# A change to a kernel

A Trainium2 kernel in raw Bass. Each change is traced through the code before it is run; then its result is given, and at the end why.

## The inputs

From the reference program:

~~~python
kernel_name = 'mk_xattn_seq_d4_seqx_r8_687a22'
~~~

The reference program's inputs, by name, type and shape:

~~~text
x: float32 [4, 256, 256]
ctx_2048: float32 [4, 64, 256]
mask_BxS2_ik0: int32 [4, 64]
mask_BxS2_bf1: bool [4, 64]
L0_xattn_q_w: float32 [256, 256]
L0_xattn_q_b: float32 [256]
L0_xattn_kv_w: float32 [256, 512]
L0_xattn_kv_b: float32 [512]
L0_xattn_out_w: float32 [256, 256]
L0_xattn_out_b: float32 [256]
L0_xattn_postnorm_w: float32 [256]
L0_xattn_mlp_w1: float32 [256, 1024]
L0_xattn_mlp_b1: float32 [1024]
L0_xattn_mlp_w2: float32 [1024, 256]
L0_xattn_mlp_b2: float32 [256]
L1_xattn_ln1_scale: float32 [256]
L1_xattn_ln1_offset: float32 [256]
L1_xattn_wq1: float32 [256, 2048]
L1_xattn_bq1: float32 [2048]
L1_xattn_wk1: float32 [256, 2048]
L1_xattn_bk1: float32 [2048]
L1_xattn_wv1: float32 [256, 2048]
L1_xattn_bv1: float32 [2048]
L1_xattn_wo1: float32 [2048, 256]
L1_xattn_bo1: float32 [256]
L1_xattn_bias_k1: float32 [1, 1, 16, 128]
L1_xattn_bias_v1: float32 [1, 1, 16, 128]
L1_xattn_ln2_scale: float32 [256]
L1_xattn_ln2_offset: float32 [256]
L1_xattn_wq2: float32 [256, 2048]
L1_xattn_bq2: float32 [2048]
L1_xattn_wk2: float32 [256, 2048]
L1_xattn_bk2: float32 [2048]
L1_xattn_wv2: float32 [256, 2048]
L1_xattn_bv2: float32 [2048]
L1_xattn_wo2: float32 [2048, 256]
L1_xattn_bo2: float32 [256]
L1_xattn_bias_k2: float32 [1, 1, 16, 128]
L1_xattn_bias_v2: float32 [1, 1, 16, 128]
L1_xattn_ln_mlp_scale: float32 [256]
L1_xattn_ln_mlp_offset: float32 [256]
L1_xattn_w_fc1: float32 [256, 1024]
L1_xattn_b_fc1: float32 [1024]
L1_xattn_w_fc2: float32 [1024, 256]
L1_xattn_b_fc2: float32 [256]
L2_xattn_ln1_w: float32 [256]
L2_xattn_ln1_b: float32 [256]
L2_xattn_q_w: float32 [256, 256]
L2_xattn_q_b: float32 [256]
L2_xattn_k_w: float32 [256, 256]
L2_xattn_k_b: float32 [256]
L2_xattn_v_w: float32 [256, 256]
L2_xattn_v_b: float32 [256]
L2_xattn_cproj_w: float32 [256, 256]
L2_xattn_cproj_b: float32 [256]
L2_xattn_ln2_w: float32 [256]
L2_xattn_ln2_b: float32 [256]
L2_xattn_fc_w: float32 [256, 1024]
L2_xattn_fc_b: float32 [1024]
L2_xattn_proj_w: float32 [1024, 256]
L2_xattn_proj_b: float32 [256]
L3_xattn_ln1_scale: float32 [256]
L3_xattn_ln1_offset: float32 [256]
L3_xattn_wq1: float32 [256, 2048]
L3_xattn_bq1: float32 [2048]
L3_xattn_wk1: float32 [256, 2048]
L3_xattn_bk1: float32 [2048]
L3_xattn_wv1: float32 [256, 2048]
L3_xattn_bv1: float32 [2048]
L3_xattn_wo1: float32 [2048, 256]
L3_xattn_bo1: float32 [256]
L3_xattn_bias_k1: float32 [1, 1, 16, 128]
L3_xattn_bias_v1: float32 [1, 1, 16, 128]
L3_xattn_ln2_scale: float32 [256]
L3_xattn_ln2_offset: float32 [256]
L3_xattn_wq2: float32 [256, 2048]
L3_xattn_bq2: float32 [2048]
L3_xattn_wk2: float32 [256, 2048]
L3_xattn_bk2: float32 [2048]
L3_xattn_wv2: float32 [256, 2048]
L3_xattn_bv2: float32 [2048]
L3_xattn_wo2: float32 [2048, 256]
L3_xattn_bo2: float32 [256]
L3_xattn_bias_k2: float32 [1, 1, 16, 128]
L3_xattn_bias_v2: float32 [1, 1, 16, 128]
L3_xattn_ln_mlp_scale: float32 [256]
L3_xattn_ln_mlp_offset: float32 [256]
L3_xattn_w_fc1: float32 [256, 1024]
L3_xattn_b_fc1: float32 [1024]
L3_xattn_w_fc2: float32 [1024, 256]
L3_xattn_b_fc2: float32 [256]
~~~

## The kernel

This version passes the check below. Parts that the changes do not touch are left out, as marked.

~~~python
import numpy as np
from contextlib import ExitStack
import concourse.bass as bass
from concourse import mybir
F32 = mybir.dt.float32
F32R = mybir.dt.float32r
I32 = mybir.dt.int32
U8 = mybir.dt.uint8
ACT = mybir.ActivationFunctionType
ALU = mybir.AluOpType
AX = mybir.AxisListType
P = 128
D = 256
DH = D // P
B = 4
S = 256
C = 64
TOK = B * S
TILES = TOK // P
H = 16
PAIRS = H // 2
HD = 16
# ... lines 23 to 25 left out
KEYS0 = S + C
VO = HD + 1
MASKED = -1.0e30
# ... lines 29 to 33 left out
COLS = {}
def _col(name, n):
    COLS[name] = (sum(w for _, w in COLS.values()), n)
for _v in ("bk", "bv", "bias_k", "bias_v"):
    for _l, _i in ATTN:
        _col(f"{_l}_{_v}{_i}", H)
for _l in ("L1", "L3"):
    _col(f"{_l}_ln_mlp_scale", DH)
    _col(f"{_l}_ln_mlp_offset", DH)
# ... lines 43 to 50 stand in the diff
_col("L2_ln1_w", DH)
_col("L2_ln1_b", DH)
_col("L2_q_b", 4)
_col("L2_k_b", 4)
# ... lines 55 to 77 left out
def build(nc, t):
    ctx = ExitStack()
    with ctx:
        def sb(name, shape, dt=F32):
            return ctx.enter_context(nc.sbuf_tensor(name, shape, dt))
        def sem(name):
            return ctx.enter_context(nc.semaphore(name))
        x = sb("x", [P, TILES, D])
        ctxT = sb("ctxT", [P, 2, DH, B * C])
        cols = sb("cols", [P, NCOLS])
        brow = sb("brow", [P, len(ROWS), D])
# ... lines 89 to 96 stand in the diff
        mask0 = sb("mask0", [P, B * C], F32R)
        mask2 = sb("mask2", [1, B * C])
        def overlay(name, shape, dt):
            with nc.sbuf_tensor(name, shape, dt) as tile:
                return tile
        arena_r = overlay("arena_r", [P, 16384], F32R)
        arena = sb("arena", [P, 16384])
# ... lines 104 to 106 left out
        kinT = arena[:, 2048:4608].rearrange("p (d b n) -> p d b n", d=DH, b=B)
        w0 = arena[:, 4608:5632].rearrange("p (w d n) -> p w d n", w=2, d=DH)
        V0 = arena[:, 5632:10752].rearrange("p (b t r c) -> p b t r c", b=B, t=VT0, r=PAIRS)
        vw0 = arena[:, 10752:11264].rearrange("p (d r e c) -> p d r e c", d=DH, r=PAIRS, e=2)
# ... lines 111 to 122 stand in the diff
        VT = sb("VT", [P, 2, B * C])
        u = sb("u", [P, 2, D])
        vpart = sb("vpart", [P, 2, D])
        KC = arena[:, 9728:13824].rearrange("p (m b n) -> p m b n", m=4, b=B)
        VC = arena[:, 13824:14912].rearrange("p (b r e c) -> p b r e c", b=B, r=PAIRS, e=2)
        ctxD = arena[:, 14912:15936].rearrange("p (d b n) -> p d b n", d=DH, b=B)
        lnb = sb("lnb", [P, 2, 2, D + 1])
        kvd = sb("kvd", [P, 2, 4 * H])
        rho = sb("rho", [P, 2])
# ... lines 132 to 137 stand in the diff
        w1L = overlay("w1L", [P, DH, F], F32R)
        w1 = sb("w1", [P, DH, F])
        w2L = overlay("w2L", [P, FT, D], F32R)
# ... lines 141 to 163 left out
        qT2 = arena[:, 4096:5120].rearrange("p (k m n) -> p k m n", k=2, m=4)
        on = arena[:, 5120:5632].rearrange("p (k n) -> p k n", k=2)
        oT = sb("oT", [P, 2, DH, P])
        hid = arena[:, 0:4096].rearrange("p (k f n) -> p k f n", k=2, f=FT)
# ... lines 168 to 173 stand in the diff
        in_w0 = sem("in_w0")
        in_base = sem("in_base")
# ... lines 176 to 181 left out
        pool_set = sem("pool_set")
        consts_ready = sem("consts_ready")
        mask_ready = sem("mask_ready")
# ... lines 185 to 187 left out
        proj_act = sem("proj_act")
        proj_dve = sem("proj_dve")
# ... lines 190 to 201 stand in the diff
        o0_ready = sem("o0_ready")
        rinv0_ready = sem("rinv0_ready")
# ... lines 204 to 237 left out
        rows_done = sem("rows_done")
# ... lines 239 to 260 left out
        def col(name, i=0, n=1):
            at = COLS[name][0] + i
            return cols[:, at:at + n]
        PASSES = ((0, 0), (0, 1), (1, 0))
        HALF = H // 2 * C
        def up_slot(l, b, f):
            if l == 2 and b == 0:
                bank, half = ((2, 4, 5, 6)[f // 2], f % 2)
            else:
                bank, half = f // 2, f % 2
# ... lines 271 to 274 left out
        JOBS = [("kc", m) for m in range(4)] + [("vc", b) for b in range(B)]
        NJ = len(JOBS)
# ... lines 277 to 287 stand in the diff
        def _(sp):
# ... lines 289 to 295 stand in the diff
            sp.dma_start(arena[:, 10752:11264].rearrange("p (d n) -> p d n", d=DH), t["vw0"]).then_inc(in_vw0, 16)
            sp.dma_start(kinT[:, :, 1:B, :], t["kinT"][:, :, 1:B, :]).then_inc(in_kin, 16)
            sp.dma_start(ctxT[:, :, :, :], t["ctxT"]).then_inc(in_w0, 16)
            sp.dma_start(ow0, t["ow0"]).then_inc(in_w0, 16)
            sp.dma_start(x[:, :, :], t["x"]).then_inc(in_w0, 16)
            sp.dma_start(brow[:, :, :], t["brow"]).then_inc(in_w0, 16)
            def load_mlp(l):
                if l > 0:
                    sp.wait_ge(rows_done, rows_before(f"M{l - 1}") + B)
                sp.dma_start(w1[:, :, :], t["w1"][l]).then_inc(in_w1, 16)
                sp.dma_start(w2[:, :, :], t["w2"][l]).then_inc(in_w2, 16)
            def load_keys(a):
                if a >= 2:
                    sp.wait_ge(wq_ready, (a - 1) * H)
                sp.dma_start(lnb[:, a % 2, :, 0:D], t["lnb"][a]).then_inc(in_ln, 16)
                for h in range(H):
                    n = a * H + h
                    if n >= RING:
# ... lines 314 to 320 stand in the diff
            sp.wait_ge(vw_ps, 2 * H)
            sp.wait_ge(vpart_ready, 2 * H)
            sp.dma_start(wp2, t["wp2"]).then_inc(in_l2, 16)
            sp.dma_start(vw2, t["vw2"]).then_inc(in_l2, 16)
            sp.wait_ge(rows_done, rows_before("M1"))
            sp.dma_start(ctxD, t["ctxD"]).then_inc(in_l2, 16)
            load_mlp(2)
            sp.wait_ge(rows_done, rows_before("M2"))
# ... lines 329 to 331 left out
            for b in range(B):
                sp.wait_ge(rows_done, rows_before("M3") + b + 1)
                sp.dma_start(t["out"][b], x[:, 2 * b:2 * b + 2, :]).then_inc(stored, 16)
            sp.wait_ge(stored, 16 * B)
# ... lines 336 to 358 stand in the diff
                    n = a * H + h
                    k = n % 2
# ... lines 361 to 366 left out
                    g.tensor_tensor(u[:, k, :], ring[:, n % RING, 512:768], scale, ALU.mult).then_inc(u_ready, 1)
# ... lines 368 to 375 left out
            def split_weights(l, j):
                c, high = j // 2, j % 2 == 0
                part = slice(c % 2 * 512, c % 2 * 512 + 512)
# ... lines 379 to 397 left out
            for n in range(TILES * PAIRS):
                pool.wait_ge(rinv0_ready, n + 1)
# ... lines 400 to 405 stand in the diff
                    split_weights(0, (n - 24) // 2)
                if n in (53, 55):
# ... lines 408 to 429 left out
            def mlp_rows(l, name):
                for b in range(B):
# ... lines 432 to 437 left out
                    for pair in range(FT // 2):
                        two = slice(2 * pair, 2 * pair + 2)
                        pool.wait_ge(hid_ready, (l * B + b) * FT + 2 * pair + 2)
                        g.tensor_tensor(hidL[:, (b + 1) % 2, two, :], hid[:, (b + 1) % 2, two, :], hidH[:, b % 2, two, :].bitcast(F32),
                                        ALU.subtract).then_inc(hidL_ready, 1)
                    if l == 1 and b == 1:
                        pool.wait_ge(rows_done, rows_before("M1"))
                        g.memset(arena[:, 9728:14912], 0.0).then_inc(kc_step, 1)
                        pool.wait_ge(kc_step, 1)
                        g.memset(VC[0:C, :, :, 0, HD:VO], 1.0).then_inc(kc_clear, 1)
                        pool.wait_ge(kc_clear, 1)
                        g.memset(VC[C:P, :, :, 1, HD:VO], 1.0).then_inc(kc_clear, 1)
# ... lines 450 to 484 left out
        def _(pe):
            mm = nc.tensor.matmul
            def project():
                for n, (kind, i) in enumerate(JOBS):
# ... lines 489 to 491 left out
                    if kind == "kc":
# ... lines 493 to 495 left out
                        mm(o[:, 0:B * C], e16q[:, :], mask2[:, :], start=False, stop=True).then_inc(proj_ps, 1)
# ... lines 497 to 500 left out
            def turn_m(l, b):
# ... lines 502 to 505 left out
                for d in range(DH):
                    for u in range(2):
                        at = d * 256 + u * P
# ... lines 509 to 511 left out
            def up(l, b, fs):
# ... lines 513 to 517 left out
                for f in fs:
                    if b >= 1 and f % 2 == 0:
                        pe.wait_ge(hid_ready, (n - 1) * FT + f + 2)
                    block = slice(f * P, (f + 1) * P)
# ... lines 522 to 529 left out
            def down(l, b):
# ... lines 531 to 533 left out
                else:
                    pe.wait_ge(rows_done, rows_before(f"M{l}") + b)
                for u in range(2):
                    at = slice(u * P, (u + 1) * P)
                    for f in range(FT):
# ... lines 539 to 543 left out
                        last = mm(o, hidL[:, 1 - k, f, at], w2H[:, f, :], start=False, stop=(f == FT - 1))
                last.then_inc(f2_ps, 1)
            def attend0():
# ... lines 547 to 555 stand in the diff
                    o = v0_out(b, j)
                    if j < 2:
                        for v in range(2):
                            for d in range(DH):
                                at = C * j + v * P
                                last = mm(o[:, v * P:(v + 1) * P], kinT[:, d, b, at:at + P], vw0[:, d, :, j, :],
                                          start=(d == 0), stop=(d == 1))
                    else:
                        for d in range(DH):
# ... lines 565 to 600 stand in the diff
                        last = nc.tensor.transpose(ps[:, 4 + c // 4, (c % 4) * P:(c % 4 + 1) * P],
                                                   prob0[:, n % 4, c * P:(c + 1) * P], ident[:, :])
# ... lines 603 to 608 stand in the diff
                        for i in (n, n + 1):
                            b, r, u = step0(i)
                            at = slice(32 * (r % 4), 32 * (r % 4) + 32)
# ... lines 612 to 614 left out
                def output(g):
# ... lines 616 to 678 stand in the diff
                        pe.wait_ge(p0_ready, N - 1)
                        up(0, 0, range(0, 4))
                    elif i == N + 1:
                        pe.wait_ge(p0_ready, N)
# ... lines 683 to 708 left out
            def keys(a, seq):
                l, i = ATTN[a]
                def products(h):
# ... lines 712 to 723 left out
                    if h == 0:
                        pe.wait_ge(rows_done, rows_before(f"T{a}"))
# ... lines 726 to 738 left out
            def tokens(a, seq):
# ... lines 740 to 747 left out
                def scores(g):
# ... lines 749 to 753 left out
                    for half in range(2):
                        cols_of = slice(4 * half, 4 * half + 4)
# ... lines 756 to 770 left out
                def output(g):
                    n, k, b = base + g, g % 2, g // 2
                    pe.wait_ge(pT_act, n + 1)
                    if g == 0:
                        pe.wait_ge(crow_ready, a + 1)
                    else:
                        pe.wait_ge(rows_done, rows_before(f"T{a}") + g)
                    for c in range(PAIRS):
                        last = mm(ps[:, 6, 0:D], pT[:, k, c, :], VW[:, b, c, :], start=(c == 0), stop=(c == PAIRS - 1))
                    last.then_inc(o_ps, 1)
# ... lines 781 to 807 left out
            def attend2(seq):
# ... lines 809 to 837 left out
                def values(g):
                    n, k, b = base + g, g % 2, g // 2
                    pe.wait_ge(pT_act, n + 1)
                    for r in range(PAIRS):
                        at = 256 + r % 4 * 2 * VO
# ... lines 843 to 845 left out
                def output(g):
                    pe.wait_ge(oT_ready, g + 1)
                    for d in range(DH):
                        last = mm(ps[:, 3, 256:512], oT[:, g % 2, d, :], vw2[:, 1, d, :], start=(d == 0), stop=(d == 1))
                    last.then_inc(o_ps, 1)
# ... lines 851 to 897 left out
            def mlp(l):
                base = l * B
                for i in range(1, B + 1):
                    if i == 1 and l == 2:
                        up(l, i, range(0, 6))
                        pe.wait_ge(rows_done, rows_before(f"M{l}"))
# ... lines 904 to 910 left out
                    if i == 1:
                        pe.wait_ge(rows_done, rows_before(f"M{l}"))
                    down(l, i - 1)
            pe.wait_ge(in_base, 32)
# ... lines 915 to 928 left out
        def job_out(eng, copy, n):
            kind, i = JOBS[n]
            o = ps[:, n % 7, :]
            if kind == "kc":
                c = COLS["L2_k_b"][0] + i
                for j in range(4):
                    at = slice(32 * j, 32 * j + 32)
# ... lines 936 to 942 left out
        def _(act):
            a_ = nc.scalar.activation
            def copy(out, in_, bias):
# ... lines 946 to 960 stand in the diff
                if j < 2:
                    last = a_(V0[:, b, 3 * j:3 * j + 2, :, HD * j:HD * j + HD],
                              o.rearrange("p (t r c) -> p t r c", t=2, r=PAIRS), ACT.Copy)
                else:
# ... lines 965 to 979 stand in the diff
                    act.wait_ge(rinv0_ready, n - 1)
                if n >= 4:
                    act.wait_ge(t0_ps, n - 3)
                for e in range(2):
                    last = a_(prob0[:, n % 4, e * KEYS0:(e + 1) * KEYS0], ps[:, 2 * (n % 2) + e, 0:KEYS0], ACT.Exp,
                              bias=nb[:, n % 2, e:e + 1], scale=-1.0, accum_out=sm[:, n % 2, e:e + 1])
                last.then_inc(p0_ready, 1)
            def values0(half):
# ... lines 988 to 991 left out
                a_(oT0[:, b % 2, :, d, :], ps[:, 6, 0:2 * P].rearrange("p (u n) -> p u n", u=2), ACT.Identity,
                   bias=col("L0_v_b", d)).then_inc(o0_ready, 1)
# ... lines 994 to 999 left out
            MLP = (("L0_postnorm_w", "zero", "L0_mlp_b1", ACT.Gelu_apprx_tanh),
# ... lines 1001 to 1012 left out
            def gelus(l, b, fs):
                n = l * B + b
                _, _, bias, gelu = MLP[l]
                for f in fs:
                    if f % 2 == 0:
                        act.wait_ge(f1_ps, n * FT + f + 2)
                    a_(hidH[:, b % 2, f, :], up_slot(l, b, f), gelu, bias=col(bias, f))
                    a_(hid[:, (b + 1) % 2, f, :], up_slot(l, b, f), gelu, bias=col(bias, f)).then_inc(hid_ready, 1)
# ... lines 1021 to 1055 stand in the diff
                    gelus(0, 0, range(0, 4))
                    turned_m(0, 1)
                elif i == N + 2:
# ... lines 1059 to 1061 left out
            def plus_one(n, bank=7):
                act.wait_ge(zT_ps, n + 1)
                a_(hT[:, n % 2, :, 0:P], ps[:, bank, 0:D].rearrange("p (d n) -> p d n", d=DH), ACT.Identity,
                   bias=ones[:, 0:1]).then_inc(h_ready, 1)
# ... lines 1066 to 1077 left out
            def keys(a, seq):
# ... lines 1079 to 1081 left out
                for step in range(H + 1):
                    n = a * H + step
                    k = n % 2
                    if step < H:
# ... lines 1086 to 1088 left out
                        a_(KT[:, k, 0, :], ps[:, k, 0:B * C], ACT.Identity, bias=kvd[:, 0, n:n + 1]).then_inc(k_ready, 1)
                        if n >= 2:
                            act.wait_ge(vw_ps, n - 1)
                        a_(VT[:, k, :], ps[:, k, 256:512], ACT.Identity, bias=kvd[:, 1, n:n + 1]).then_inc(v_ready, 1)
# ... lines 1093 to 1096 left out
                    if step >= 1:
# ... lines 1098 to 1101 left out
                        a_(A[:, :, :, h // 2, slots, :].rearrange("p d g s k -> p (d g) s k"),
                           ps[:, 2 + k, :].rearrange("p (dg s k) -> p dg s k", dg=4, s=2), ACT.Copy).then_inc(a_act, 1)
                        act.wait_ge(vw_ps, n + 1)
                        a_(VW[C:P, 1 - h % 2:B:2, h // 2, :], ps[C:P, 4 + k, :].rearrange("p (g n) -> p g n", g=2),
                           ACT.Copy).then_inc(vw_act, 1)
# ... lines 1107 to 1185 left out
        def _(dve):
# ... lines 1187 to 1191 left out
                dve.wait_ge(dve_step, steps[0])
            def copy(out, in_, bias):
# ... lines 1194 to 1221 stand in the diff
                    dve.wait_ge(p0_ready, n - 1)
                j = 2 * (n % 2)
                v.tensor_reduce(nb[:, n % 2, :], ps[:, j:j + 2, 0:KEYS0], AX.X, ALU.min).then_inc(nb_ready, 1)
# ... lines 1225 to 1234 left out
                    dve.wait_ge(w0_pool, n - 1)
                v.reciprocal(rinv[:, k, 0:2], sm[:, k, 0:2]).then_inc(rinv0_ready, 1)
# ... lines 1237 to 1243 stand in the diff
                    link(v.tensor_tensor_reduce(sq[:, 0:D], src, src, 1.0 / D, 0.0, ALU.mult, ALU.add, mv[:, k, u, 1:2]))
                else:
                    link(v.bn_stats(stat[:, k, u, :], src))
                    link(v.bn_aggr(mv[:, k, u, :], stat[:, k, u, :]))
                return v.tensor_scalar(var[:, k, u:u + 1], mv[:, k, u, 1:2], 1e-6 if rms else 1e-5, None, ALU.add)
# ... lines 1249 to 1272 left out
            N = TILES * PAIRS
            for i in range(N + 3):
                step, b = i % 16, i // 16
                if step in (5, 7) and 1 <= b < B:
                    rows0(2 * (b - 1) + (0 if step == 5 else 1))
                if i < N:
# ... lines 1279 to 1290 stand in the diff
                    dve.wait_ge(rows_done, 2)
                    mlp_spread(0, 0)
                elif i == 52:
                    dve.wait_ge(rows_done, 4)
# ... lines 1295 to 1319 left out
            def mlp(l):
                base = l * B
                def add(b):
                    dve.wait_ge(f2_ps, base + b + 1)
                    dve.wait_ge(xb_ready, TILES * XB_AT[f"M{l}"] + 2 * b + 2)
                    v.tensor_tensor(x[:, 2 * b:2 * b + 2, :], ps[:, 5:7, 0:D], x[:, 2 * b:2 * b + 2, :], ALU.add)\
                        .then_inc(rows_done, 1)
                mlp_split(l, 1)
                for b in range(B):
                    if b == 0:
                        dve.wait_ge(rows_done, rows_before(f"M{l}"))
# ... lines 1331 to 1337 left out
                if l == 1:
                    dve.wait_ge(zmT_ps, base + B)
                    dve.wait_ge(rows_done, rows_before("M1") + B // 2 + 1)
# ... lines 1341 to 1373 left out
            def tokens(a, seq):
                base = seq * TILES
                def softmax(g):
# ... lines 1377 to 1380 left out
                    part = [slice(0, H // 2), slice(H // 2, H)]
# ... lines 1382 to 1434 left out
            def attend2(seq):
# ... lines 1436 to 1446 left out
                def values(g):
# ... lines 1448 to 1452 left out
                    v.tensor_tensor(on[:, k, :].rearrange("p (q h c) -> p q h c", q=2, h=PAIRS), o[:, :, :, 0:HD],
                                    rk.unsqueeze(3).broadcast_to([P, 2, PAIRS, HD]), ALU.mult).then_inc(on_ready, 1)
                tile_z("L2", base + 2, 2)
                queries(0)
                for i in range(TILES + 3):
# ... lines 1458 to 1471 left out
                    if i >= 3:
# ... lines 1473 to 1475 left out
                        v.tensor_tensor(x[:, g, :], ps[:, 3, 256:512], x[:, g, :], ALU.add).then_inc(rows_done, 1)
# ... lines 1477 to 1482 left out
                    if i == TILES - 3:
                        dve.wait_ge(rows_done, rows_before("L2") + 2)
                        mlp_spread(2, 0)
                    elif i == TILES - 2:
                        mlp_z(2, 0)
                        dve.wait_ge(rows_done, rows_before("L2") + 4)
# ... lines 1489 to 1507 left out
def _halves(w):
    return np.ascontiguousarray(np.asarray(w).reshape(-1, P, w.shape[-1]).transpose(1, 0, 2))
def _padded(w):
# ... lines 1511 to 1524 stand in the diff
    out[:, HD] = row16
    return out.reshape(4, P).T
def _layout(i):
# ... lines 1528 to 1532 left out
    kinT = _halves(np.ascontiguousarray(kin.reshape(B * KEYS0, D).T)).reshape(P, DH, B, KEYS0)
    cT = np.ascontiguousarray(i["ctx_2048"].reshape(B * C, D).T)
    cTs = np.ascontiguousarray(cT.reshape(D, 2, 2, C)[:, :, ::-1].reshape(D, B * C))
    cD = np.repeat(cT.reshape(D, B, 1, C), 2, axis=2).reshape(D, B * 2 * C)
    cols = np.zeros((P, NCOLS), f)
# ... lines 1538 to 1549 stand in the diff
        elif name == "L2_q_b":
            v = _padded_bias(i[name], 1.0)
        elif name == "L2_k_b":
# ... lines 1553 to 1565 left out
    return {
# ... lines 1567 to 1569 left out
        "x": np.ascontiguousarray(i["x"].reshape(TILES, P, D).transpose(1, 0, 2)),
        "cols": cols,
        "mask_i": i["mask_BxS2_ik0"].reshape(1, B * C),
# ... lines 1573 to 1579 stand in the diff
        "vw2": np.stack([_halves(i["L2_v_w"]), _halves(i["L2_cproj_w"])], axis=1),
        "brow": brow,
        "w1": np.stack([_halves(i[k]) for k in ("L0_mlp_w1", "L1_w_fc1", "L2_fc_w", "L3_w_fc1")]),
# ... lines 1583 to 1603 left out
~~~

## The check

Each version is built for the chip and then run in the instruction-level simulator with its race detector on. The run must end, and the outputs must be finite and agree with the reference within bounds. A version can fail by a data race, a semaphore race, a deadlock, NaN or inf, wrong values, a read of memory that it has not written, or a refusal by the build. The simulator fills memory that was never written with NaN and refuses most reads of bytes that still belong to an earlier tile.

## Change 1, to the kernel above

~~~diff
--- before.py
+++ after.py
@@ -43,8 +43,6 @@
     _col(f"{_l}_b_fc1", FT)
 _col("L0_q_b", DH)
 _col("L0_k_b", DH)
-_col("row48", 1)
-_col("strip", 4)
 _col("L0_v_b", DH)
 _col("L0_postnorm_w", DH)
 _col("L0_mlp_b1", FT)
@@ -89,8 +87,7 @@
         ident = sb("ident", [P, P])
         ones = sb("ones", [P, P])
         e16q = sb("e16q", [1, P])
-        e48_f = sb("e48_f", [P, P])
-        e48 = sb("e48", [P, P], F32R)
+        qb0 = sb("qb0", [P, DH])
         mask_i = sb("mask_i", [P, B * C], I32)
         mask_u = sb("mask_u", [1, B * C], U8)
         mask_f = sb("mask_f", [P, B * C])
@@ -111,12 +108,9 @@
         ow0 = arena[:, 11264:11776].rearrange("p (d n) -> p d n", d=DH)
         prob0 = arena[:, 11776:11776 + 4 * 2 * KEYS0].rearrange("p (k n) -> p k n", k=4)
         x0 = arena[:, 14336:16384].rearrange("p (t n) -> p t n", t=TILES)
-        copies_f = arena[:, 0:512].rearrange("p (w c n) -> p w c n", w=2, c=2)
         HL = sb("HL", [P, DH, 2, KEYS0 + S], F32R)
-        first_r = overlay("first_r", [P, 2048 + 3 * KEYS0 + 6 * S], F32R)
-        copies = first_r[:, 0:2048].rearrange("p (j w c n) -> p j w c n", j=4, w=2, c=2)
-        K0 = first_r[:, 2048:2048 + 3 * KEYS0].rearrange("p (k n) -> p k n", k=3)
-        Q0 = first_r[:, 2048 + 3 * KEYS0:2048 + 3 * KEYS0 + 3 * S].rearrange("p (k n) -> p k n", k=3)
+        first_r = overlay("first_r", [P, 2 * 4 * KEYS0], F32R)
+        K0 = first_r[:, :].rearrange("p (m j n) -> p m j n", m=2, j=4)
         PN = H * C + H
         prob = sb("prob", [P, 2, PN])
         wq = sb("wq", [P, 2, 2, D], F32R)
@@ -132,6 +126,8 @@
         vacc = sb("vacc", [P, D])
         crow = sb("crow", [P, D])
         bo = sb("bo", [1, 4, D])
+        first_q = overlay("first_q", [P, 2 * 4 * 2 * S], F32R)
+        Q0 = first_q[:, :].rearrange("p (m j e n) -> p m j e n", m=2, j=4, e=2)
         ring = sb("ring", [P, RING, WIDTH])
         wp2 = ring[:, 0:2, 0:4 * D]
         vw2 = ring[:, 2, 0:4 * D].rearrange("p (w d n) -> p w d n", w=2, d=DH)
@@ -168,6 +164,8 @@
         hidL = arena_r[:, 0:4096].rearrange("p (k f n) -> p k f n", k=2, f=FT)
         hidH = arena_r[:, 5632:9728].rearrange("p (k f n) -> p k f n", k=2, f=FT)
         ps = ctx.enter_context(nc.psum_tensor("ps", [P, 8, 512], F32))
+        spare_k = nc.dram_tensor("spare_k", (B, 2, 2, P, KEYS0), F32).ap()
+        spare_q = nc.dram_tensor("spare_q", (B, 2, 2, P, S), F32).ap()
         in_vec = sem("in_vec")
         in_vw0 = sem("in_vw0")
         in_kin = sem("in_kin")
@@ -190,12 +188,15 @@
         s0_ps = sem("s0_ps")
         nb_ready = sem("nb_ready")
         p0_ready = sem("p0_ready")
-        kq_ps = sem("kq_ps")
+        hl_out = [sem(f"hl_out{i}") for i in range(2)]
+        in_k0 = [sem(f"in_k0_{i}") for i in range(2)]
+        in_q0 = [sem(f"in_q0_{i}") for i in range(2)]
+        q0_set = sem("q0_set")
+        k0_mask = sem("k0_mask")
+        w0_scaled = sem("w0_scaled")
         base_ps = sem("base_ps")
         base_copied = sem("base_copied")
         hl_ready = sem("hl_ready")
-        copies_ready = sem("copies_ready")
-        kq_ready = sem("kq_ready")
         v0_ps = sem("v0_ps")
         v0_ready = sem("v0_ready")
         pv0_ps = sem("pv0_ps")
@@ -277,11 +278,13 @@
         def step0(n):
             quad, s = n // 4, n % 4
             return quad // 4, 2 * (quad % 4) + s % 2, s // 2
-        def last_step0(pair):
-            return 4 * (pair // 2) + 2 + pair % 2
+        def base0_out(t):
+            bank = 7 - t if t < 4 else 7
+            return ps[:, bank, 0:S] if t % 2 else ps[:, bank, 0:KEYS0]
         def v0_out(b, j):
-            bank = 4 + j if b == 0 and j < 2 else 6
-            return ps[:, bank, 256:512]
+            if j < 2:
+                return ps[:, 7 if b else 3, 256 * j:256 * j + 256]
+            return ps[:, 7 if b else 2, 0:P]
         block = ctx.enter_context(nc.Block())
         SEQ = (0, 1, 3, 4)
         @block.sync
@@ -289,7 +292,6 @@
             sp.dma_start(w0, t["w0"]).then_inc(in_base, 16)
             sp.dma_start(kinT[:, :, 0, :], t["kinT"][:, :, 0, :]).then_inc(in_base, 16)
             sp.dma_start(cols[:, :], t["cols"]).then_inc(in_vec, 16)
-            sp.dma_start(copies_f, t["copies"]).then_inc(in_vec, 16)
             sp.dma_start(mask_i[:, :], t["mask_i"]).then_inc(in_vec, 16)
             sp.dma_start(mask_u[:, :], t["mask_u"]).then_inc(in_vec, 16)
             sp.dma_start(bo[:, :, :], t["bo"]).then_inc(in_vec, 16)
@@ -314,7 +316,34 @@
                         sp.wait_ge(vw_ps, n - RING + 1)
                         sp.wait_ge(vpart_ready, n - RING + 1)
                     sp.dma_start(ring[:, n % RING, :], t["heads"][a, h]).then_inc(in_ring[n % RING], 16)
+            def spread0(b, m):
+                q = 2 * b + m
+                for w, (spare, at) in enumerate(((spare_k, slice(0, KEYS0)), (spare_q, slice(KEYS0, KEYS0 + S)))):
+                    sp.wait_ge(hl_ready, 2 * q + w + 1)
+                    sp.dma_start(spare[b, m].rearrange("c p n -> p c n"), HL[:, m, :, at].bitcast(F32))\
+                        .then_inc(hl_out[w], 16)
+                if b >= 1:
+                    sp.wait_ge(s0_ps, 16 * (b - 1) + 8 * m + 8)
+                sp.wait_ge(hl_out[0], 16 * (q + 1))
+                for block, part in enumerate((0, 1, 0)):
+                    sp.dma_start(K0[32 * block:32 * block + 32, m, :, :].bitcast(F32),
+                                 spare_k[b, m, part].rearrange("(j q) n -> q j n", j=4)).then_inc(in_k0[m], 16)
+                sp.wait_ge(hl_out[1], 16 * (q + 1))
+                if q == 0:
+                    sp.wait_ge(q0_set, 1)
+                for block, part in enumerate((0, 0, 1)):
+                    for e in range(2):
+                        at = 32 * block + 16 * e
+                        sp.dma_start(Q0[at:at + 16, m, :, e, :].bitcast(F32),
+                                     spare_q[b, m, part].rearrange("(j e q) n -> e q j n", j=4, e=2)[e])\
+                            .then_inc(in_q0[m], 16)
+            spread0(0, 0)
+            spread0(0, 1)
             load_mlp(0)
+            for b in range(1, B):
+                spread0(b, 0)
+                spread0(b, 1)
+            sp.wait_ge(s0_ps, TILES * PAIRS)
             load_keys(0)
             load_mlp(1)
             load_keys(1)
@@ -336,23 +365,31 @@
         @block.gpsimd
         def _(pool):
             g = nc.gpsimd
+            g.memset(K0[96:97, :, :, :].bitcast(F32), 0.0).then_inc(pool_set, 1)
+            g.memset(Q0[96:97, :, :, :, :].bitcast(F32), 1.0).then_inc(pool_set, 1)
+            pool.wait_ge(pool_set, 2)
             g.memset(ident[:, :], 0.0).then_inc(pool_set, 1)
             g.memset(ones[:, :], 1.0).then_inc(pool_set, 1)
             g.memset(e16q[:, :], 0.0).then_inc(pool_set, 1)
-            g.memset(e48_f[:, :], 0.0).then_inc(pool_set, 1)
             g.memset(V0, 0.0).then_inc(pool_set, 1)
-            pool.wait_ge(pool_set, 5)
+            pool.wait_ge(pool_set, 6)
             g.affine_select(out=ident[:, :], in_=ident[:, :], compare_op=ALU.not_equal, fill=1.0,
                             base=0, pattern=[[-1, P]], channel_multiplier=1).then_inc(pool_set, 1)
             g.memset(e16q[:, :].rearrange("p (q r) -> p q r", q=4)[:, :, HD:HD + 1], 1.0).then_inc(pool_set, 1)
-            g.memset(e48_f[0:1, :].rearrange("p (q r) -> p q r", q=2)[:, :, 48:49], 1.0).then_inc(pool_set, 1)
             g.memset(lnb[:, :, 1, D:D + 1], 1.0).then_inc(pool_set, 1)
             pool.wait_ge(pool_set, 9)
             g.memset(neg_half[:, :], -0.5).then_inc(consts_ready, 1)
             pool.wait_ge(consts_ready, 1)
             def add_row(dst, n, name):
                 g.tensor_tensor(dst[:, n, :], x[:, n, :], brow[:, ROWS.index(name), :], ALU.add).then_inc(xb_ready, 1)
-            pool.wait_ge(in_vec, 80)
+            pool.wait_ge(in_vec, 64)
+            def mask_row(b, m):
+                g.tensor_copy(K0[96:97, m, :, 0:C], mask0[96:97, b * C:(b + 1) * C].unsqueeze(1).broadcast_to([1, 4, C]))\
+                    .then_inc(k0_mask, 1)
+            pool.wait_ge(mask_ready, 1)
+            mask_row(0, 0)
+            mask_row(0, 1)
+            pool.wait_ge(k0_mask, 2)
             def keys(a, heads):
                 scale, shift = lnb[:, a % 2, 0, 0:D], lnb[:, a % 2, 1, 0:D]
                 for h in heads:
@@ -400,6 +437,10 @@
                 w = prob0[:, n % 4, :].rearrange("p (e c) -> p e c", e=2)
                 g.tensor_tensor(w, w, rinv[:, n % 2, 0:2].unsqueeze(2).broadcast_to([P, 2, KEYS0]), ALU.mult)\
                     .then_inc(w0_pool, 1)
+                if n % 16 == 8 and n // 16 + 1 < B:
+                    mask_row(n // 16 + 1, 0)
+                elif n % 16 == 0 and n > 0:
+                    mask_row(n // 16, 1)
                 if n < TILES:
                     add_row(x0, n, "L0_out_b")
                 if 24 <= n < 56 and n % 2 == 0:
@@ -547,9 +588,10 @@
                 N = TILES * PAIRS
                 def base(t):
                     b, m, w = t // 4, t // 2 % 2, t % 2
-                    o = ps[:, 6, 256:512] if w else ps[:, 7, 0:KEYS0]
+                    if t == 1:
+                        pe.wait_ge(w0_scaled, 1)
                     for d in range(DH):
-                        last = mm(o, w0[:, w, d, m * P:(m + 1) * P], kinT[:, d, b, C * w:KEYS0],
+                        last = mm(base0_out(t), w0[:, w, d, m * P:(m + 1) * P], kinT[:, d, b, C * w:KEYS0],
                                   start=(d == 0), stop=(d == 1))
                     last.then_inc(base_ps, 1)
                 def values_of(b, j):
@@ -565,36 +607,25 @@
                             mm(o[0:C, 0:P], kinT[:, d, b, S:KEYS0], vw0[:, d, :, 0, :], start=(d == 0), stop=(d == 1))
                             last = mm(o[C:P, 0:P], kinT[:, d, b, 0:C], vw0[:, d, :, 1, :], start=(d == 0), stop=(d == 1))
                     last.then_inc(v0_ps, 1)
-                def spread(n):
-                    pair, w = n // 2, n % 2
-                    b, r = pair // PAIRS, pair % PAIRS
-                    m, j = r // 4, r % 4
-                    cols_of = slice(KEYS0, KEYS0 + S) if w else slice(0, KEYS0)
-                    width = S if w else KEYS0
-                    if n >= 1:
-                        pe.wait_ge(kq_ready, n)
-                    pe.wait_ge(hl_ready, 4 * b + 2 * m + w + 1)
-                    for c in range(2):
-                        last = mm(ps[:, 7, 0:width], copies[:, j, w, c, :], HL[:, m, c, cols_of],
-                                  start=(c == 0), stop=(c == 1 and w == 1))
-                    if w == 0:
-                        last = mm(ps[:, 7, 0:C], e48[:, :], mask0[:, b * C:(b + 1) * C], start=False, stop=True)
-                    last.then_inc(kq_ps, 1)
                 def scores(n):
                     b, r, u = step0(n)
-                    pair = b * PAIRS + r
-                    pe.wait_ge(kq_ready, 2 * pair + 2)
+                    m, j = r // 4, r % 4
+                    if n % 8 == 0:
+                        pe.wait_ge(in_k0[m], 48 * (b + 1))
+                        pe.wait_ge(in_q0[m], 96 * (b + 1))
+                        pe.wait_ge(k0_mask, 2 * b + m + 1)
+                    if n == 1:
+                        pe.wait_ge(v0_ready, 3)
                     if n >= 2:
                         pe.wait_ge(p0_ready, n - 1)
                     for e in range(2):
-                        at = slice(C * e, C * e + C)
-                        last = mm(ps[:, 2 * (n % 2) + e, 0:KEYS0], Q0[at, pair % 3, u * P:(u + 1) * P],
-                                  K0[at, pair % 3, :], start=True, stop=True)
+                        last = mm(ps[:, 2 * (n % 2) + e, 0:KEYS0], Q0[0:97, m, j, e, u * P:(u + 1) * P],
+                                  K0[0:97, m, j, :], start=True, stop=True)
                     last.then_inc(s0_ps, 1)
                 def turn(n):
                     pe.wait_ge(w0_pool, n + 1)
                     if n == 0:
-                        pe.wait_ge(v0_ready, 2)
+                        pe.wait_ge(hl_ready, 4)
                     else:
                         pe.wait_ge(pt0_ready, n)
                     for c in range(VT0):
@@ -603,6 +634,8 @@
                     last.then_inc(t0_ps, 1)
                 def values(n):
                     pe.wait_ge(pt0_ready, n + 2)
+                    if n % 16 == 0:
+                        pe.wait_ge(v0_ready, 3 * (n // 16) + 3)
                     if n % 8 == 0 and n > 0:
                         pe.wait_ge(o0_ready, n // 8)
                     for c in range(VT0):
@@ -616,63 +649,59 @@
                     if g == 0:
                         pe.wait_ge(in_w0, 16 * 4)
                     pe.wait_ge(o0_ready, 2 * (g // 2 + 1))
-                    bank = 7 if g == TILES - 1 else 6
+                    bank = 6 if g == TILES - 2 else 7
                     for d in range(DH):
                         last = mm(ps[:, bank, 256:512], oT0[:, g // 2 % 2, g % 2, d, :], ow0[:, d, :],
                                   start=(d == 0), stop=(d == 1))
                     last.then_inc(o_ps, 1)
-                base(0)
-                base(1)
+                def aside(step, b):
+                    more = b + 1 < B
+                    t = 4 * (b + 1)
+                    if step == 0 and more:
+                        pe.wait_ge(in_kin, 16)
+                        pe.wait_ge(v0_ready, 3 * b + 3)
+                        base(t)
+                    elif step == 2 and more:
+                        pe.wait_ge(hl_ready, t + 1)
+                        base(t + 1)
+                    elif step == 4 and b >= 1:
+                        if more:
+                            pe.wait_ge(hl_ready, t + 2)
+                        output(2 * (b - 1))
+                    elif step == 6 and b >= 1:
+                        pe.wait_ge(rows_done, 2 * (b - 1) + 1)
+                        output(2 * (b - 1) + 1)
+                    elif step == 8 and more:
+                        if b >= 1:
+                            pe.wait_ge(rows_done, 2 * b)
+                        else:
+                            pe.wait_ge(hl_ready, t + 2)
+                        base(t + 2)
+                    elif step == 10 and more:
+                        pe.wait_ge(hl_ready, t + 3)
+                        base(t + 3)
+                    elif step == 12 and more:
+                        pe.wait_ge(hl_ready, t + 4)
+                        values_of(b + 1, 0)
+                        values_of(b + 1, 1)
+                    elif step == 14 and more:
+                        pe.wait_ge(v0_ready, 3 * (b + 1) + 2)
+                        values_of(b + 1, 2)
+                for t in range(4):
+                    base(t)
                 pe.wait_ge(in_vw0, 16)
-                values_of(0, 0)
-                values_of(0, 1)
+                for j in range(3):
+                    values_of(0, j)
                 pe.wait_ge(consts_ready, 1)
-                pe.wait_ge(mask_ready, 1)
-                pe.wait_ge(copies_ready, 1)
-                for n in range(4):
-                    spread(n)
                 for i in range(N + 4):
-                    step, b = i % 16, i // 16
                     if i < N:
                         scores(i)
-                    late = i == 1 or step in (9, 13) and b + 1 < B
-                    if i + 4 < N and not late:
-                        spread(i + 4)
                     if 3 <= i < N + 3:
                         turn(i - 3)
                     if i >= 5 and i % 2 == 1:
-                        if step == 1 and b < B:
-                            pe.wait_ge(v0_ready, 3 * b + 3)
-                        elif step in (5, 7) and b >= 1:
-                            pe.wait_ge(rows_done, 2 * (b - 1) + (1 if step == 5 else 2))
-                        elif step in (9, 13) and b + 1 < B:
-                            pe.wait_ge(hl_ready, 4 * (b + 1) + (2 if step == 9 else 4))
-                        elif step in (11, 15) and b + 1 < B:
-                            pe.wait_ge(v0_ready, 3 * (b + 1) + (1 if step == 11 else 2))
                         values(i - 5)
-                    if late:
-                        pe.wait_ge(hl_ready, 3 if i == 1 else 4 * (b + 1) + (1 if step == 9 else 3))
-                        spread(i + 4)
-                    if i == 0 or step in (8, 12) and b + 1 < B:
-                        if i == 8:
-                            pe.wait_ge(in_kin, 16)
-                        pe.wait_ge(kq_ready, i + 5)
-                        base(2 if i == 0 else 4 * (b + 1) + (0 if step == 8 else 2))
-                    if step == 0 and b < B:
-                        if b == 0:
-                            pe.wait_ge(hl_ready, 2)
-                        values_of(b, 2)
-                    elif i == 2:
-                        pe.wait_ge(v0_ready, 3)
-                        base(3)
-                    elif step in (4, 6) and 1 <= b < B:
-                        output(2 * (b - 1) + (0 if step == 4 else 1))
-                    elif step in (8, 12) and b + 1 < B:
-                        if step == 12:
-                            pe.wait_ge(o0_ready, 2 * b + 1)
-                        base(4 * (b + 1) + (1 if step == 8 else 3))
-                    elif step in (10, 14) and b + 1 < B:
-                        values_of(b + 1, 0 if step == 10 else 1)
+                    if i < N:
+                        aside(i % 16, i // 16)
                     if i == N - 1:
                         turn_m(0, 0)
                     elif i == N:
@@ -946,15 +975,17 @@
                 if bias is None:
                     return a_(out, in_, ACT.Copy)
                 return a_(out, in_, ACT.Identity, bias=bias)
-            act.wait_ge(in_vec, 80)
+            act.wait_ge(in_vec, 64)
             def base0(t):
                 m, w = t // 2 % 2, t % 2
                 b, at = t // 4, slice(KEYS0, KEYS0 + S) if w else slice(0, KEYS0)
                 act.wait_ge(base_ps, t + 1)
                 if b >= 1:
-                    act.wait_ge(kq_ps, 2 * (PAIRS * (b - 1) + 4 * m + 3) + w + 1)
-                a_(HL[:, m, 0, at], ps[:, 6, 256:512] if w else ps[:, 7, 0:KEYS0], ACT.Identity,
-                   bias=col("L0_q_b" if w else "L0_k_b", m)).then_inc(base_copied, 1)
+                    act.wait_ge(hl_out[w], 16 * (2 * (b - 1) + m + 1))
+                if t == 1:
+                    act.wait_ge(w0_scaled, 2)
+                a_(HL[:, m, 0, at], base0_out(t), ACT.Identity,
+                   bias=qb0[:, m:m + 1] if w else col("L0_k_b", m)).then_inc(base_copied, 1)
             def values_of0(b, j):
                 act.wait_ge(v0_ps, 3 * b + j + 1)
                 o = v0_out(b, j)
@@ -965,15 +996,6 @@
                     a_(V0[0:C, b, 2, :, 0:HD], o[0:C, 0:P].rearrange("p (r c) -> p r c", r=PAIRS), ACT.Copy)
                     last = a_(V0[C:P, b, 2, :, HD:2 * HD], o[C:P, 0:P].rearrange("p (r c) -> p r c", r=PAIRS), ACT.Copy)
                 last.then_inc(v0_ready, 1)
-            def spread0(n):
-                pair, w = n // 2, n % 2
-                act.wait_ge(kq_ps, n + 1)
-                if pair >= 3:
-                    act.wait_ge(s0_ps, last_step0(pair - 3) + 1)
-                if w == 0:
-                    a_(K0[:, pair % 3, :], ps[:, 7, 0:KEYS0], ACT.Copy).then_inc(kq_ready, 1)
-                else:
-                    a_(Q0[:, pair % 3, :], ps[:, 7, 0:S], ACT.Identity, bias=col("row48")).then_inc(kq_ready, 1)
             def exp0(n):
                 act.wait_ge(nb_ready, n + 1)
                 if n >= 2:
@@ -1021,35 +1043,22 @@
                     if f == FT // 2 - 1 and 1 <= b < B - 1:
                         turned_m(l, b + 1)
             N = TILES * PAIRS
-            base0(0)
-            base0(1)
-            act.wait_ge(consts_ready, 1)
-            spread0(0)
-            values_of0(0, 0)
-            values_of0(0, 1)
-            for n in range(1, 4):
-                spread0(n)
+            for t in range(4):
+                base0(t)
+            for j in range(3):
+                values_of0(0, j)
             for i in range(N + 4):
                 step, b = i % 16, i // 16
-                late = i == 1 or step in (9, 13) and b + 1 < B
-                if i + 4 < N and not late:
-                    spread0(i + 4)
                 if i < N:
                     exp0(i)
-                if late:
-                    spread0(i + 4)
-                if i == 0:
-                    base0(2)
-                if step == 0 and b < B:
-                    values_of0(b, 2)
-                elif i == 2:
-                    base0(3)
-                elif step in (8, 12) and b + 1 < B:
-                    t = 4 * (b + 1) + (0 if step == 8 else 2)
-                    base0(t)
-                    base0(t + 1)
-                elif step in (10, 14) and b + 1 < B:
-                    values_of0(b + 1, 0 if step == 10 else 1)
+                if b + 1 < B:
+                    if step in (0, 2, 8, 10):
+                        base0(4 * (b + 1) + (0, 2, 8, 10).index(step))
+                    elif step == 12:
+                        values_of0(b + 1, 0)
+                        values_of0(b + 1, 1)
+                    elif step == 14:
+                        values_of0(b + 1, 2)
                 if i == N - 1:
                     turned_m(0, 0)
                 elif i == N + 1:
@@ -1194,28 +1203,27 @@
                 if bias is None:
                     return v.tensor_copy(out, in_)
                 return v.tensor_scalar(out, in_, bias, None, ALU.add)
-            dve.wait_ge(in_vec, 80)
-            for j in range(4):
-                last = v.tensor_scalar(copies[:, j, :, :, :], copies_f, col("strip", j), None, ALU.mult)
-            last.then_inc(copies_ready, 1)
+            v.memset(Q0[0:96, :, :, :, :].bitcast(F32), 0.0).then_inc(q0_set, 1)
+            dve.wait_ge(in_base, 32)
+            v.tensor_scalar(w0[:, 1, :, :], w0[:, 1, :, :], -1.0 / HD, None, ALU.mult).then_inc(w0_scaled, 1)
+            dve.wait_ge(in_vec, 64)
+            v.tensor_scalar(qb0[:, :], col("L0_q_b", 0, DH), -1.0 / HD, None, ALU.mult).then_inc(w0_scaled, 1)
             at_k, at_bias = COLS["L1_bk1"][0], COLS["L1_bias_k1"][0]
             v.tensor_tensor(kvd[:, :, :].rearrange("p w n -> p (w n)"), cols[:, at_k:at_k + 8 * H],
                             cols[:, at_bias:at_bias + 8 * H], ALU.subtract).then_inc(kvd_ready, 1)
             link(v.tensor_copy(mask_f[:, :], mask_i[:, :]))
             v.tensor_scalar(mask0[:, :], mask_f[:, :], 0.0, -MASKED, ALU.is_equal, ALU.mult)
             link(v.tensor_copy(mask2[:, :], mask_u[:, :]))
-            v.tensor_scalar(mask2[:, :], mask2[:, :], 0.0, MASKED, ALU.is_equal, ALU.mult)
-            dve.wait_ge(consts_ready, 1)
-            v.tensor_copy(e48[:, :], e48_f[:, :]).then_inc(mask_ready, 1)
+            v.tensor_scalar(mask2[:, :], mask2[:, :], 0.0, MASKED, ALU.is_equal, ALU.mult).then_inc(mask_ready, 1)
             def split0(t):
                 m, w = t // 2 % 2, t % 2
                 at = slice(KEYS0, KEYS0 + S) if w else slice(0, KEYS0)
                 dve.wait_ge(base_copied, t + 1)
-                v.scalar_tensor_tensor(HL[:, m, 1, at], ps[:, 6, 256:512] if w else ps[:, 7, 0:KEYS0],
-                                       col("L0_q_b" if w else "L0_k_b", m), HL[:, m, 0, at].bitcast(F32),
+                v.scalar_tensor_tensor(HL[:, m, 1, at], base0_out(t),
+                                       qb0[:, m:m + 1] if w else col("L0_k_b", m), HL[:, m, 0, at].bitcast(F32),
                                        ALU.add, ALU.subtract).then_inc(hl_ready, 1)
-            split0(0)
-            split0(1)
+            for t in range(4):
+                split0(t)
             def max0(n):
                 dve.wait_ge(s0_ps, n + 1)
                 if n >= 2:
@@ -1237,7 +1245,7 @@
             def rows0(g):
                 dve.wait_ge(o_ps, g + 1)
                 dve.wait_ge(xb_ready, g + 1)
-                bank = 7 if g == TILES - 1 else 6
+                bank = 6 if g == TILES - 2 else 7
                 v.tensor_tensor(x0[:, g, :], ps[:, bank, 256:512], x0[:, g, :], ALU.add).then_inc(rows_done, 1)
             def spread(src, k, u, rms):
                 if rms:
@@ -1279,12 +1287,8 @@
                     max0(i)
                 if 1 <= i <= N:
                     invert0(i - 1)
-                if i == 1 or i == 3:
-                    split0(2 if i == 1 else 3)
-                elif step in (9, 13) and b + 1 < B:
-                    t = 4 * (b + 1) + (0 if step == 9 else 2)
-                    split0(t)
-                    split0(t + 1)
+                if step in (1, 3, 9, 11) and b + 1 < B:
+                    split0(4 * (b + 1) + (1, 3, 9, 11).index(step))
                 if i >= 3:
                     copy0(i - 3)
                 if i == 50:
@@ -1511,14 +1515,6 @@
     out = np.zeros((w.shape[0], H, 32), w.dtype)
     out[:, :, :HD] = w.reshape(w.shape[0], H, HD)
     return out.reshape(w.shape[0], H * 32)
-def _copies():
-    out = np.zeros((4, 2, HD, 2, 2, 2, 4, HD), np.float32)
-    for w, blocks in enumerate(("HLH", "HHL")):
-        for j, part in enumerate(blocks):
-            for e in range(2):
-                for c in range(HD):
-                    out[:, e, c, w, "HL".index(part), e, j, c] = -1.0 / HD if w else 1.0
-    return out.reshape(P, 2, 2, P)
 def _padded_bias(v, row16):
     out = np.zeros((H, 32), v.dtype)
     out[:, :HD] = v.reshape(H, HD)
@@ -1538,12 +1534,7 @@
     for name, (at, n) in COLS.items():
         if name == "zero":
             continue
-        if name == "row48":
-            v = np.zeros((P, 1), f)
-            v[48::C] = 1.0
-        elif name == "strip":
-            v = np.repeat(np.eye(n, dtype=f), P // n, axis=0)
-        elif name == "L0_k_b":
+        if name == "L0_k_b":
             v = kvb[:, 0].reshape(n, P).T
         elif name == "L0_v_b":
             v = kvb[:, 1].reshape(n, P).T
@@ -1573,7 +1564,6 @@
         "mask_u": np.ascontiguousarray(i["mask_BxS2_bf1"]).view(np.uint8).reshape(1, B * C),
         "bo": np.stack([i[f"{l}_bo{k}"] for l, k in ATTN])[None],
         "w0": np.stack([_halves(np.ascontiguousarray(kvw[:, :, 0])), _halves(i["L0_q_w"])], axis=1),
-        "copies": _copies(),
         "vw0": _halves(np.ascontiguousarray(kvw[:, :, 1])),
         "ow0": _halves(i["L0_out_w"]),
         "wp2": _halves(np.concatenate([_padded(i["L2_q_w"]), _padded(i["L2_k_w"])], axis=1)),
~~~

### Trace

1. Hunks in order.
- `_col`: `row48` and `strip` go.
- Tiles: `e48_f` and `e48` go, and `qb0` [P,2] comes.
- `first_r` becomes 2560 words, all `K0`. `first_q` has 4096 words for `Q0` and lies under `ring`.
- DRAM `spare_k` and `spare_q` are added.
- Semaphores `hl_out`, `in_k0`, `in_q0`, `q0_set`, `k0_mask` and `w0_scaled` come. `kq_*` and `copies_ready` go.
- PSUM: `base0_out` uses banks 7, 6, 5, 4, then 7. `v0_out` uses banks 3, 3, 2 for b=0 and 7 afterwards.
- SP: the `copies` load goes, `spread0` comes, and an `s0_ps` wait stands before `load_keys(0)`.
- Pool: row 96 memsets and `mask_row`.
- PE: `spread` goes, `scores` contracts 97 rows, and `aside` replaces the old schedule.
- ACT: base and value copies are rescheduled.
- DVE: the `Q0` memset and the `w0` and bias scaling come, and `split0` is rescheduled.
- Host: `_copies` and its input go.

2. Do the input counts still match? `in_vec` had five loads (80). The `copies` load is gone, so four give 64, and Pool, ACT and DVE all wait for 64. `pool_set` has two memsets, then ident, ones, e16q and V0, which makes 6. Three more make 9, and `pool.wait_ge(pool_set, 9)` fits.

3. DMA chain at q=0. `sp.wait_ge(hl_ready, 2 * q + w + 1)` gives 1 and 2, matching splits t=0 and t=1. Then `hl_out[0]` must reach 16, three K loads raise `in_k0[0]` to 48, and six Q loads raise `in_q0[0]` to 96. `scores(0)` asks for 48 and 96, each the full total, so no partial count can meet them. At b=2, m=1, q=5: `hl_ready` 11 and 12 come from t=10 and t=11. At b=3, m=1, q=7: 15 and 16, with `in_k0[1]` at 192. Each `hl_out[w]` has one DMA in flight, since SP waits for 16(q+1) before the next. SP waits on completion counts between the DRAM write and read, as the Trainium skill's DMA page requires.

4. Overwrites. K0/Q0 half m for b>=1 waits `s0_ps >= 16(b-1)+8m+8`. `step0` gives r=0..3 in the first eight steps, so m=0 is read only there, and this closes. For HL, ACT waits `hl_out[w]` at 16(2(b-1)+m+1), which is exactly the export of the previous b. DVE follows through `base_copied`.

5. Is every one of the 97 rows written? K rows 0-95 come in three DMA blocks and row 96 from the Pool memset and mask copy. Q rows 0-95 are zeroed by DVE, and SP waits `q0_set` before overwriting 16-row parts. Row 96 is 1.0, and PE waits `consts_ready` after it. Pool's mask copy for b=1, m=0 comes at n=8, when `rinv0_ready >= 9` means nine scores are done. For m=1 it comes at n=16, after 17 scores. `k0_mask` reaches 3 and 4 before scores 16 and 24.

6. Arithmetic. K parts H,L,H meet Q parts H,H,L. The other e's rows of Q are zero. -1/HD moved into `w0[:,1]` and `qb0`. PE waits `w0_scaled` 1 before t=1, and ACT waits 2 before using `qb0`. The mask term is 1 times +1e30, and Exp uses scale -1. Values agree.

7. Operands. `K0[...].bitcast(F32)` takes DMA and memset writes, and matmul reads it as F32R. The DMA bytes come from F32R results in HL, and 0 and 1 need no rounding. Whether the builder objects to such a producer is something the Trainium skill does not say, so a refusal stays possible. `first_q` needs 16384 bytes under `ring`, whose RING and WIDTH are in lines left out. The new `s0_ps` wait of 64 guards the ring loads.

8. PSUM at startup. `v0_out(0, 0)` is `ps[:, 3, 0:256]`, and `v0_out(0, 1)` is `ps[:, 3, 256:512]`: one bank, all four quadrants. PE runs `for j in range(3): values_of(0, j)`. The body of `values_of` goes from `o = v0_out(b, j)` straight to the matmuls and holds no wait. ACT runs `act.wait_ge(v0_ps, 3 * b + j + 1)`, so at b=0, j=0 it needs only 1. Can ACT read bank 3 columns 0-255 while PE writes columns 256-511? The increment to 1 comes from the last matmul of j=0, and PE then begins j=1 without hearing from ACT. Nothing orders ACT's read against those writes. Before the change these were banks 4 and 5.

9. Does a wait elsewhere close it? `scores(1)` waits `v0_ready` 3, but that stands after all three value groups. ACT's earlier `base0(2)` and `base0(3)` may delay its read, which is timing and not order. Disjoint columns do not help: the Trainium skill's PSUM page says two engines in one bank and quadrant collide whatever the address.

10. The same in the loop, b=0, step 12: `pe.wait_ge(hl_ready, t + 4)`, then `values_of(1, 0)` and `values_of(1, 1)`, both in bank 7. ACT reads j=0 once `v0_ps >= 4`, while PE writes j=1 of bank 7. It repeats for b+1=2 and 3. At step 14, `pe.wait_ge(v0_ready, 3 * (b + 1) + 2)` does protect j=2, so only the pair j=0, 1 is open. `gelus`, by contrast, waits for both halves of a bank (`f + 2`) before reading.

11. Other shares. Base t=4 in bank 7 follows `v0_ready` 3, and the t=0 splits finished before `scores(0)`. `base(5)` waits `hl_ready` 5. `output(1)` waits `rows_done` 1. `turn(0)` in banks 4 and 5 waits `hl_ready` 4. These close. No circular wait appears: SP's `spread0(1,0)` needs `s0_ps` 8, `hl_ready` 5 and 6, all reached before `scores(16)`.

12. Weighing. The unordered PE write and ACT read in bank 3, repeated in bank 7, holds on every schedule as a missing order. A builder refusal over F32R producers would come earlier but is only possible. The forecast is a data race reported as a PSUM bank conflict between `values_of` and `values_of0`.

Verdict before the run: it fails with a data race (chance of passing: 17 in 100).

### Result

The version failed with a data race.

~~~text
PsumBankConflict: PSUM bank conflict (core 0): Activation READ(ps) and the earlier PE WRITE(ps) both use PSUM bank 3, partitions 0-31, and nothing orders them: the earlier instruction is PE instruction #16 and engine Activation is only synchronized with PE instructions through #12.
Prior Instruction I-1540 :  PE Matmult out=[dt.float32@ps_set+1920:[[4096, 128], [1, 128]]] in=[dt.float32@arena_set+11024:[[16384, 128], [32, 8], [1, 16]], dt.float32@arena_set+3520:[[16384, 128], [1, 128]]] start_tensor_calc=False stop_tensor_calc=True tile_size=(128, 128) tile_position=(0, 0)  update:S[v0_ps]++1
Current Instruction I-7229 : ACT Activation wait:S[v0_ps]>=1 out=[dt.float32@arena_set+5632:[[16384, 128], [32, 16], [1, 16]]] in=[dt.float32@ps_set+1536:[[4096, 128], [1, 256]], 0, 1, 0] func=ActivationFunctionType.Copy  update:S[v0_ready]++1
~~~

## Trying a fix

Step 8 found it: at `v0_ps` 1 ACT reads bank 3 beside PE's second group; step 10 adds bank 7. ACT must await both groups. The change also removed ACT's `consts_ready` wait, leaving its `V0` writes unordered with Pool's `g.memset(V0, 0.0)`; that wait must return.

~~~diff
--- before.py
+++ after.py
@@ -988,5 +988,5 @@
                    bias=qb0[:, m:m + 1] if w else col("L0_k_b", m)).then_inc(base_copied, 1)
             def values_of0(b, j):
-                act.wait_ge(v0_ps, 3 * b + j + 1)
+                act.wait_ge(v0_ps, 3 * b + max(j, 1) + 1)
                 o = v0_out(b, j)
                 if j < 2:
@@ -1046,4 +1046,5 @@
             for t in range(4):
                 base0(t)
+            act.wait_ge(consts_ready, 1)
             for j in range(3):
                 values_of0(0, j)
~~~

For j=0 and j=1 ACT now waits for count 3b+2, after both writes to the shared bank. PE has no wait between those groups, so no cycle arises; j=2 keeps its count and PE guard. `consts_ready` needs only Pool's own setup and follows the `V0` memset. The remaining risks are a refusal or fault in the DRAM spread or F32R producers, and space or bank conflicts at left-out lines. Chance of passing: 80 in 100.

The patched version failed with a data race.

~~~text
RaceCondition: Serialization hazard (Pool instruction with Q7 core 6 reading SBUF partitions 96-111 then Pool instruction with Q7 core 0 reading SBUF partitions 96-111): the earlier instruction is Pool instruction #34 and engine Pool is only synchronized with Pool instructions through #30 when the current instruction issues; two Q7 cores both reading, or both writing, the same 16 SBUF partitions at the same time can corrupt data and hang the Pool engine (seen on trn2 hardware). Make the Pool engine wait for the earlier instruction's completion before it issues the current one.
Earlier instruction:
I-458 :  PL TensorTensor wait:S[rinv0_ready]>=9 out=[dt.float32@arena_set+11776:[[16384, 128], [1, 640]]] in=[dt.float32@arena_set+11776:[[16384, 128], [1, 640]], dt.float32@rinv_set:[[32, 128], [1, 2], [0, 320]]] op=AluOpType.mult  update:S[w0_pool]++1
Current instruction:
[cut]
~~~

### A second try, on top of the first

The bank conflict no longer shows; a fault it hid does. Pool #34, I-458, waits for `rinv0_ready` 9, so it is the 128-partition multiply at n=8, in which core 6 reads partitions 96-111. The current instruction is cut, but `mask_row(1, 0)` follows at n=8. Its operand starts at partition 96, so core 0 reads 96-111. Pool is synchronized only through #30. Change 1 added `mask_row` without waits. The hazard also runs the other way: at n=8, 16, 24, 32, 40 and 48 a wide multiply follows a mask copy. A repair needs a wait for `w0_pool` n+1 before each copy, and one for the copy's completion after it. Inside `mask_row` that count is 2b+m+1: 1 and 2 at startup, then 3 to 8.

~~~diff
--- before.py
+++ after.py
@@ -387,4 +387,5 @@
                 g.tensor_copy(K0[96:97, m, :, 0:C], mask0[96:97, b * C:(b + 1) * C].unsqueeze(1).broadcast_to([1, 4, C]))\
                     .then_inc(k0_mask, 1)
+                pool.wait_ge(k0_mask, 2 * b + m + 1)
             pool.wait_ge(mask_ready, 1)
             mask_row(0, 0)
@@ -438,4 +439,6 @@
                 g.tensor_tensor(w, w, rinv[:, n % 2, 0:2].unsqueeze(2).broadcast_to([P, 2, KEYS0]), ALU.mult)\
                     .then_inc(w0_pool, 1)
+                if n % 8 == 0 and n > 0:
+                    pool.wait_ge(w0_pool, n + 1)
                 if n % 16 == 8 and n // 16 + 1 < B:
                     mask_row(n // 16 + 1, 0)
~~~

Each mask copy now starts after the wide multiply has completed on every core, and the next Pool instruction starts after the copy. Both waits count increments that Pool has already issued, so they add no cycle. `w0_pool` gains exactly one per n, and the copies run in the order of their counts. What remains is a later fault that this one hid, likely in DMA sharing or the left-out lines around `ring` and the last outputs. Chance of passing: 80 in 100.

The patched version passed the check.

The check confirms the patched version; it was not run on a chip. The repair cures the bank fault and the Pool hazard, and gives up overlap around six loop copies. The waits at n=56 and after the first startup copy order more than needed. "Change 1 added `mask_row` without waits" holds for its body only: `pool.wait_ge(k0_mask, 2)` followed the startup calls. At n=24, 32, 40 and 48 `split_weights` is called between the mask copy and the next wide multiply; part of its body is left out, and the wait inside `mask_row` stands before it too. The `consts_ready` hunk was not tested alone.

## Why change 1 failed

The runs reported two faults in the change. The first is decided by the rule in the message and the Trainium skill's PSUM page: two engines may not use one bank and quadrant unordered, even on disjoint columns. In the earlier kernel j=0 and j=1 at b=0 had banks 4 and 5; for later b both used bank 6, in separate steps with a `v0_ready` wait between them. By that page a chip would be harmed when the two overlap: PSUM_COLLISION and wrong data in the reader (not run).

The second is decided by the rule in the second message: two Q7 cores may not both read, or both write, the same 16 partitions at once. Pool counts its cores from the operand's start partition, so an operand starting at 96 and one over all 128 partitions give rows 96-111 to different cores. Queue order does not keep those cores apart; a wait for completion or an explicit drain does. The hazard is real on trn2. The earlier kernel had no `mask_row`; its mask reached the scores through a PE matmul with `e48`.

The trace in hindsight. The forecast was right for the first run. Step 8 decided it, step 9 rightly found that `scores(1)` comes too late, and step 10 rightly found bank 7 open (not reported in any run).

There are two omissions. Step 5 checked `mask_row` against the scores and `k0_mask` counts, but not against the neighbouring Pool instructions, whose operands start at partition 0. That became the second run's fault.

Change 1 also removed ACT's `act.wait_ge(consts_ready, 1)`, and the trace never asked what then orders Pool's `g.memset(V0, 0.0)` before `values_of0` writes `V0`. No printed wait does. The patched version puts that wait back; no run reported this fault.

The runs settle step 7's doubt whether the builder would refuse the F32R bitcasts: the build went through.

To carry over. When a change moves two PSUM outputs into halves of one bank, check that the reader of the first half waits for the producer of the second, or that this producer waits for that reader. When it deletes a block, check which other writes the deleted wait ordered, here the `V0` memset. When it adds a Pool instruction that starts at another partition, check whether it and its Pool neighbours let different cores both read, or both write, the same 16 partitions; where they do, a completion wait or an explicit drain must stand between them, on both sides.
